# A change to a kernel

A Trainium2 kernel in raw Bass. Each change is traced through the code before it is run; then its result is given, and at the end why.

## The inputs

From the reference program:

~~~python
kernel_name = 'mk_recurrent_d2_jaxref_r8_80c78b'
~~~

The reference program's inputs, by name, type and shape:

~~~text
L0_attn_x: float32 [1, 1024, 256]
L0_attn_Wq: float32 [256, 256]
L0_attn_bq: float32 [256]
L0_attn_Wk: float32 [256, 256]
L0_attn_bk: float32 [256]
L0_attn_Wv: float32 [256, 256]
L0_attn_bv: float32 [256]
L0_attn_Wo: float32 [256, 256]
L0_attn_bo: float32 [256]
L0_ffn_wq_gate: int32 [704, 256]
L0_ffn_s_gate: float32 [704]
L0_ffn_wq_up: int32 [704, 256]
L0_ffn_s_up: float32 [704]
L0_ffn_wq_down: int32 [256, 704]
L0_ffn_s_down: float32 [256]
L1_attn_Wq: float32 [256, 2048]
L1_attn_Wk: float32 [256, 512]
L1_attn_Wv: float32 [256, 512]
L1_attn_Wo: float32 [2048, 256]
L1_ffn_Wr: float32 [8, 256]
L1_ffn_Wg: float32 [8, 176, 256]
L1_ffn_Wu: float32 [8, 176, 256]
L1_ffn_Wd: float32 [8, 256, 176]
L1_ffn_Wsg: float32 [352, 256]
L1_ffn_Wsu: float32 [352, 256]
L1_ffn_Wsd: float32 [256, 352]
~~~

## The kernel

This version passes the check below. Parts that the changes do not touch are left out, as marked.

~~~python
from contextlib import ExitStack
import numpy as np
import concourse.bass as bass
from concourse import mybir
F32, F32R = mybir.dt.float32, mybir.dt.float32r
F16, BF16, I32 = mybir.dt.float16, mybir.dt.bfloat16, mybir.dt.int32
ALU = mybir.AluOpType
ACT = mybir.ActivationFunctionType
AX = mybir.AxisListType
P = 128
T = 1024
D = 256
NT = T // P
NK = D // P
HALF = 512
NC = T // HALF
# ... lines 17 to 24 left out
KV1, GH1, DH1 = 4, 4, 128
# ... lines 26 to 31 left out
GWCOLS1 = NK * (GH1 * P + P + P)
def chunks_of(i):
    return (i * P + P + HALF - 1) // HALF
def chunks_before(units, tile_of):
    before = [0]
    for u in range(units):
        before.append(before[-1] + chunks_of(tile_of(u)))
# ... lines 39 to 51 left out
    def sem(self, name):
        return self.stack.enter_context(self.nc.semaphore(self.tag + name))
class Count:
    def __init__(self, sem, per):
        self.sem, self.per = sem, per
    def prime(self, eng):
        eng.sem_inc(self.sem, self.per)
    def at(self, g, n):
        return g * self.per + (self.per + n)
def f32(ap):
    return ap.bitcast(F32)
# ... lines 63 to 70 left out
def layer_norm(nc, tag, x_tok, xn_hi, xn_lo, ident, loads, side_jobs=None):
    with Scope(nc, tag) as s:
# ... lines 73 to 82 left out
        sd_done, norm_done = s.sem("ln_sd_done"), s.sem("ln_norm_done")
        xT_ready, hi_done, lo_done = s.sem("ln_xT_ready"), s.sem("ln_hi_done"), s.sem("ln_lo_done")
        with nc.Block() as block:
# ... lines 86 to 95 left out
            def _(dve):
# ... lines 97 to 108 left out
                dve.tensor_tensor(y[:, 1, :], y[:, 0, :], y[:, 0, :], ALU.mult).then_inc(small_done, 1)
                dve.wait_ge(small_done, 3)
                dve.tensor_tensor(y[:, 2, :], y[:, 1, :], ve[:, :], ALU.mult).then_inc(small_done, 1)
                dve.wait_ge(small_done, 4)
                dve.tensor_scalar(y[:, 1, :], y[:, 2, :], -0.5, 1.5, ALU.mult, ALU.add)\
                   .then_inc(small_done, 1)
                dve.wait_ge(small_done, 5)
                dve.tensor_tensor(rstd[:, :], y[:, 0, :], y[:, 1, :], ALU.mult).then_inc(small_done, 1)
                dve.wait_ge(small_done, 6)
                for t in range(NT):
                    dve.tensor_scalar(xn[:, t, :], x_tok[:, t, :], mv[:, t, 0:1], rstd[:, t:t + 1],
                                      ALU.subtract, ALU.mult).then_inc(norm_done, 1)
# ... lines 121 to 129 left out
            def _(pe):
                if loads:
                    pe.wait_ge(loaded, 16 * len(loads))
                for t in range(NT):
                    pe.wait_ge(norm_done, t + 1)
# ... lines 135 to 147 left out
def project0(nc, xn_hi, xn_lo, w_hi, w_lo, bias, rope_c, rope_s, ident, qT, kT, v3):
    QK = 2 * H0 * DH0
    with Scope(nc) as s:
# ... lines 151 to 164 left out
        with nc.Block() as block:
# ... lines 166 to 190 left out
            def _(dve):
                for t in range(NT):
# ... lines 193 to 204 left out
                    def table(tab, lo):
                        v = tab[:, t, :, lo::2] if lo is not None else tab[:, t, :, :]
                        n = DH0 // 2 if lo is not None else DH0
                        return v.unsqueeze(2).broadcast_to([P, 2, H0, n])
                    dve.tensor_tensor(y1, x, table(rope_c, None), ALU.mult).then_inc(rope_step, 1)
                    dve.tensor_tensor(y2[:, :, :, 0::2], x[:, :, :, 1::2], table(rope_s, 0),
                                      ALU.mult).then_inc(rope_step, 1)
                    dve.tensor_tensor(y2[:, :, :, 1::2], x[:, :, :, 0::2], table(rope_s, 1),
                                      ALU.mult).then_inc(rope_step, 1)
                    dve.wait_ge(rope_step, 4 * t + 3)
                    dve.tensor_tensor(rot[:, t % 2, :], t1[:, :], t2[:, :], ALU.add).then_inc(rope_step, 1)
                    for a, z in enumerate((zq, zk)):
                        r = rot[:, t % 2, a * D:a * D + D].rearrange("p (h d) -> p h d", h=H0)\
                            .unsqueeze(2).broadcast_to([P, H0, 2, DH0])
# ... lines 219 to 239 left out
            def _(act):
                for t in range(NT + 1):
                    if t < NT:
# ... lines 243 to 245 left out
                        for a, z in enumerate((zq, zk)):
                            r = rot[:, t % 2, a * D:a * D + D].rearrange("p (h d) -> p h d", h=H0)\
                                .unsqueeze(2).broadcast_to([P, H0, 2, DH0])
# ... lines 249 to 257 left out
def attention0(nc, qT, kT, v3, ident, ident_bf, mask, att):
    PER = 2 * NT * GH0
    tile_of = lambda u: u // GH0 % NT
    before = chunks_before(PER, tile_of)
    CH = before[-1]
    RING = 3
    with Scope(nc) as s:
# ... lines 265 to 267 left out
        prob = s.sb("a0_prob", [P, RING, T], F32)
# ... lines 269 to 272 left out
        rinv = s.sb("a0_rinv", [P, 2, GH0], F32)
# ... lines 274 to 277 left out
        zeroed = s.sem("a0_zeroed")
        staged = [s.sem(f"a0_staged{b}") for b in range(2)]
        scores_ready, max_done, exp_done = s.sem("a0_scores_ready"), s.sem("a0_max_done"), s.sem("a0_exp_done")
        pT_ready, hi_done, lo_done = s.sem("a0_pT_ready"), s.sem("a0_hi_done"), s.sem("a0_lo_done")
        o_ready, o_taken, rinv_done, out_done = (s.sem("a0_o_ready"), s.sem("a0_o_taken"),
                                                 s.sem("a0_rinv_done"), s.sem("a0_out_done"))
        NSTAGE = 2 * (GH0 // 2) + 1 + 1
        with nc.Block() as block:
            @block.sync
            def _(sp):
                sp.wait_ge(zeroed, 4)
# ... lines 289 to 306 left out
            def _(pool):
                for b in range(2):
                    for e in range(2):
                        rows = slice(64 - 64 * e, 128 - 64 * e)
                        pool.memset(f32(qs[b][rows, e::2, :]), 0.0).then_inc(zeroed, 1)
            @block.tensor
            def _(pe):
                with pe.Fori(0, 2, 1) as g:
                    for step in range(PER + 5):
                        if step < PER:
                            u = step
                            i, h, b = tile_of(u), u % GH0, u // (PER // 2)
# ... lines 319 to 321 left out
                            if u >= 2:
                                pe.wait_ge(exp_done, g * PER + (u - 1))
# ... lines 324 to 330 left out
                        if 3 <= step < PER + 3:
                            u = step - 3
                            i = tile_of(u)
                            pe.wait_ge(exp_done, g * PER + (u + 1))
                            for c in range(chunks_of(i)):
# ... lines 336 to 339 left out
                                for j in js:
                                    last = pe.transpose(X[m % 2][:, (j % 4) * P:(j % 4) * P + P],
                                                        prob[:, u % RING, j * P:j * P + P], ident[:, :])
                                last.then_inc(pT_ready, 1)
                        if step >= 5:
                            u = step - 5
                            i, h, b = tile_of(u), u % GH0, u // (PER // 2)
# ... lines 347 to 360 left out
            def _(act):
                with act.Fori(0, 2, 1) as g:
                    for step in range(PER + 3):
                        if 1 <= step < PER + 1:
                            u = step - 1
                            i = tile_of(u)
# ... lines 367 to 370 left out
                            act.activation(prob[:, u % RING, 0:n], S[u % 2][:, 0:n], ACT.Exp,
                                           bias=neg_max[:, u % 8:u % 8 + 1],
                                           accum_out=sums[:, u // GH0 % 4, u % GH0:u % GH0 + 1])\
                               .then_inc(exp_done, 1)
                        if step >= 3:
                            u = step - 3
                            i = tile_of(u)
# ... lines 378 to 387 left out
            def _(dve):
                with dve.Fori(0, 2, 1) as g:
                    for step in range(PER + 9):
                        if step < PER:
                            u = step
                            n = (tile_of(u) + 1) * P
# ... lines 394 to 396 left out
                        if 3 <= step < PER + 3:
                            u = step - 3
                            i = tile_of(u)
# ... lines 400 to 408 left out
                        if step >= 9 and step % GH0 == 1:
# ... lines 410 to 413 left out
                            dve.reciprocal(rinv[:, r % 2, :], sums[:, r % 4, :]).then_inc(rinv_done, 1)
# ... lines 415 to 418 left out
                            dve.wait_ge(rinv_done, g * done + (r + 1))
                            dve.wait_ge(o_taken, g * done + (r + 1))
                            dve.tensor_tensor(
# ... lines 422 to 424 left out
                                rinv[:, r % 2, :].unsqueeze(2).broadcast_to([P, GH0, DH0]),
                                ALU.mult).then_inc(out_done, 1)
def project_out0(nc, att, wo_hi, wo_lo, bo, ident, sT):
    with Scope(nc) as s:
# ... lines 429 to 431 left out
        acc = [s.ps(f"o0_acc{c}", [P, 2 * HALF]) for c in range(NC)]
        aT_ready, hi_done, lo_done, y_ready, y_done = (
            s.sem("o0_aT_ready"), s.sem("o0_hi_done"), s.sem("o0_lo_done"), s.sem("o0_y_ready"), s.sem("o0_y_done"))
        with nc.Block() as block:
            @block.tensor
            def _(pe):
# ... lines 438 to 443 left out
                for c in range(NC):
                    pe.wait_ge(lo_done, NK * (c + 1))
                    sl = slice(c * HALF, c * HALF + HALF)
                    for m in range(NK):
                        three_pass(pe, acc[c][:, m * HALF:m * HALF + HALF],
                                   [(wo_hi[:, k, m * P:m * P + P], wo_lo[:, k, m * P:m * P + P],
# ... lines 450 to 461 left out
            def _(dve):
# ... lines 463 to 471 left out
                for c in range(NC):
                    for m in range(NK):
                        n += 1
                        dve.wait_ge(y_ready, n)
                        dve.tensor_scalar(sT[:, m, c * HALF:c * HALF + HALF],
                                          acc[c][:, m * HALF:m * HALF + HALF],
                                          bo[:, m:m + 1], None, ALU.add).then_inc(y_done, 1)
def gated_ffn(nc, tag, tiles, weights, cols, offset, scales, down_scale, xn_hi, xn_lo, gate_hi, gT,
              side_loads=None, side_jobs=None):
    routed = gate_hi is not None
    with Scope(nc) as s:
# ... lines 483 to 495 left out
        acc = [s.ps(f"{tag}_acc{c}", [P, HALF]) for c in range(NK * NC)]
# ... lines 497 to 504 left out
        zeroed, opened, all_down, g_done = (s.sem(f"{tag}_zeroed"), s.sem(f"{tag}_opened"),
                                            s.sem(f"{tag}_all_down"), s.sem(f"{tag}_g_done"))
        NL = 2 if scales is not None else 1
        passes = tiles // 2
        half = lambda c: slice(c * HALF, c * HALF + HALF)
        def w(t, part, k):
            at = (part * NK + k) * P
            return t[:, at:at + P]
        def down(pe, b, stop):
            for c in range(NC):
                for m in range(NK):
                    cut = slice(m * P, m * P + P)
                    last = three_pass(pe, acc[m * NC + c][:, :],
# ... lines 518 to 520 left out
        with nc.Block() as block:
            @block.sync
            def _(sp):
                sp.dma_start(raw[0][:, :], weights[0, :, :]).then_inc(loaded[0], 16)
                if scales is not None:
# ... lines 526 to 528 left out
                with sp.Fori(0, passes, 1) as g:
                    for b in range(2):
                        n = 1 - b
                        sp.wait_ge(wd_lo_done[n].sem, wd_lo_done[n].at(g, b))
                        sp.dma_start(raw[n][:, :], weights[g * 2 + (b + 1), :, :]).then_inc(loaded[n], 16)
                        if scales is not None:
                            sp.wait_ge(h_done[n].sem, h_done[n].at(g, NC * b))
                            sp.dma_start(sc[n][:, :], scales[g * 2 + (b + 1), :, :]).then_inc(loaded[n], 16)
            @block.gpsimd
            def _(pool):
                for t in (h_hi, h_lo, wd_hi, wd_lo):
                    pool.memset(f32(t[1][:, :]), 0.0).then_inc(zeroed, 1)
# ... lines 541 to 543 left out
            def _(pe):
                pe.wait_ge(zeroed, 4)
                for b in range(2):
                    down_done[b].prime(pe)
                for a in acc:
# ... lines 549 to 551 left out
                with pe.Fori(0, passes, 1) as g:
                    for b in range(2):
# ... lines 554 to 559 left out
                        for c in range(NC):
                            pe.wait_ge(h_done[1 - b].sem, h_done[1 - b].at(g, c + 1 if b else 0))
# ... lines 562 to 570 left out
                        pe.wait_ge(wd_lo_done[1 - b].sem, wd_lo_done[1 - b].at(g, b))
                        pe.wait_ge(h_lo_done[1 - b].sem, h_lo_done[1 - b].at(g, NC * b))
                        down(pe, 1 - b, False).then_inc(down_done[1 - b].sem, 1)
                pe.wait_ge(wd_lo_done[1].sem, wd_lo_done[1].at(passes - 1, 1))
                pe.wait_ge(h_lo_done[1].sem, h_lo_done[1].at(passes - 1, NC))
                down(pe, 1, True).then_inc(all_down, 1)
            @block.scalar
            def _(act):
# ... lines 579 to 583 left out
                with act.Fori(0, passes, 1) as g:
                    for b in range(2):
                        for c in range(NC):
                            act.wait_ge(gate_ready[b], g * NC + (c + 1))
                            act.wait_ge(h_done[1 - b].sem, h_done[1 - b].at(g, c + 1 if b else 0))
                            act.activation(sg[:, c, :], G[c][:, :], ACT.Silu,
                                           **({"scale": sc[b][:, 0:1]} if scales is not None else {}))\
                               .then_inc(silu_done[b], 1)
                            if c == 0:
                                act.wait_ge(down_done[b].sem, down_done[b].at(g, b))
# ... lines 594 to 598 left out
                        for c in range(NC):
                            act.wait_ge(h_done[b].sem, h_done[b].at(g, c + 1))
# ... lines 601 to 603 left out
                for m in range(NK):
                    for c in range(NC):
                        act.activation(gT[:, m, half(c)], acc[m * NC + c][:, :], ACT.Silu,
                                       **({"scale": down_scale[:, m:m + 1]} if down_scale is not None else {}))\
                           .then_inc(g_done, 1)
            @block.vector
            def _(dve):
# ... lines 611 to 618 left out
                with dve.Fori(0, passes, 1) as g:
                    for b in range(2):
                        for c in range(NC):
# ... lines 622 to 629 left out
                            dve.wait_ge(h_hi_done[1 - b].sem, h_hi_done[1 - b].at(g, c + 1 if b else 0))
                            dve.wait_ge(h_lo_done[1 - b].sem, h_lo_done[1 - b].at(g, c + 1 if b else 0))
                            if routed:
                                dve.tensor_tensor(h1[:, c, :], U[c][:, :], sg[:, c, :], ALU.mult)\
# ... lines 634 to 636 left out
                                dve.tensor_tensor(hh[:, c, :], G[c][:, :], h1[:, c, :], ALU.mult)\
                                   .then_inc(h_done[b].sem, 1)
                            else:
                                dve.scalar_tensor_tensor(hh[:, c, :], U[c][:, :], sc[b][:, 1:2], sg[:, c, :],
                                                         ALU.mult, ALU.mult).then_inc(h_done[b].sem, 1)
                        for c in range(NC):
                            dve.wait_ge(h_hi_done[b].sem, h_hi_done[b].at(g, c + 1))
                            dve.tensor_tensor(h_lo[b][:, half(c)], hh[:, c, :], f32(h_hi[b][:, half(c)]),
                                              ALU.subtract).then_inc(h_lo_done[b].sem, 1)
def combine0(nc, xT, sT, gT, ident, x_tok):
    with Scope(nc) as s:
# ... lines 648 to 651 left out
        with nc.Block() as block:
            @block.vector
            def _(dve):
                for c in range(NC):
                    sl = slice(c * HALF, c * HALF + HALF)
                    dve.tensor_tensor(prod[:, :, sl], sT[:, :, sl], gT[:, :, sl], ALU.mult)\
# ... lines 658 to 678 left out
def route1(nc, xn_hi, xn_lo, wr, earlier, ident, gate_hi):
    E = 16
    with Scope(nc) as s:
# ... lines 682 to 692 left out
        wr_hi_done, step, act_step = s.sem("r1_wr_hi_done"), s.sem("r1_step"), s.sem("r1_act_step")
        logits_ready, lt_ready, wt_ready = s.sem("r1_logits_ready"), s.sem("r1_lt_ready"), s.sem("r1_wt_ready")
        zeroed, g_hi_done = s.sem("r1_zeroed"), s.sem("r1_g_hi_done")
        with nc.Block() as block:
            @block.gpsimd
            def _(pool):
                pool.memset(f32(gate_hi[:, :]), 0.0).then_inc(zeroed, 1)
                pool.memset(wt[:, :, E1:E1 + 1], 1.0).then_inc(zeroed, 1)
                pool.memset(wt[:, :, E1 + 1:E], 0.0).then_inc(zeroed, 1)
            @block.scalar
            def _(act):
# ... lines 704 to 710 left out
                act.wait_ge(zeroed, 3)
# ... lines 712 to 716 left out
            def _(pe):
# ... lines 718 to 729 left out
                pe.wait_ge(zeroed, 3)
# ... lines 731 to 735 left out
            def _(dve):
# ... lines 737 to 743 left out
                wide = lambda v: v.unsqueeze(2).broadcast_to([P, NT, E1])
# ... lines 745 to 751 left out
                dve.reciprocal(rank[:, 0, 0:NT], sm[:, :]).then_inc(step, 1)
                done(5)
                dve.tensor_tensor(e[:, 2, :, :], e[:, 1, :, :], wide(rank[:, 0, 0:NT]), ALU.mult)\
                   .then_inc(step, 1)
                done(6)
                this = e[:, 2, :, :].unsqueeze(3).broadcast_to([P, NT, E1, E1])
                other = e[:, 2, :, :].unsqueeze(2).broadcast_to([P, NT, E1, E1])
                c4 = lambda n: cmp[:, n, :, :].rearrange("p t (a b) -> p t a b", a=E1)
                dve.tensor_tensor(c4(0), other, this, ALU.is_gt).then_inc(step, 1)
                dve.tensor_tensor(c4(1), other, this, ALU.is_equal).then_inc(step, 1)
                done(8)
                dve.tensor_tensor(cmp[:, 2, :, :], cmp[:, 1, :, :],
                                  earlier[:, :].unsqueeze(1).broadcast_to([P, NT, E1 * E1]), ALU.mult)\
                   .then_inc(step, 1)
                done(9)
                dve.tensor_tensor(cmp[:, 1, :, :], cmp[:, 0, :, :], cmp[:, 2, :, :], ALU.add)\
                   .then_inc(step, 1)
                done(10)
                dve.tensor_reduce(rank[:, 0, :].rearrange("p (t e) -> p t e", t=NT), c4(1), AX.X, ALU.add)\
                   .then_inc(step, 1)
                done(11)
                dve.tensor_scalar(rank[:, 1, :], rank[:, 0, :], float(TOPK) - 0.5, None, ALU.is_lt)\
                   .then_inc(step, 1)
                done(12)
                dve.tensor_tensor(wt[:, :, 0:E1], e[:, 2, :, :],
                                  rank[:, 1, :].rearrange("p (t e) -> p t e", t=NT), ALU.mult)\
                   .then_inc(step, 1)
                for c in range(NC):
                    sl = slice(c * HALF, c * HALF + HALF)
                    dve.wait_ge(g_hi_done, c + 1)
                    dve.tensor_tensor(gate_hi[32:32 + E, sl], WT[c][0:E, :], f32(gate_hi[0:E, sl]),
                                      ALU.subtract).then_inc(step, 1)
def attention1(nc, xn_hi, xn_lo, raw, w_hi, w_lo, w_qkv, w_out, rope_c, rope_s, ident, ident_bf, mask, acc):
    PER = NT * GH1
    PAIRS = PER // 2
    tile_of = lambda u: u // GH1
    FIRST = NT // NC * GH1
    NH = GH1 + 2
    NP = NH * NC
    RH = GH1 + 1
    QC = RH * NC
    head_of = lambda n: (GH1, *range(GH1), GH1 + 1)[n % NH]
    bank_of = lambda n: n % 4 if n < NH else 3 - 2 * (n % 2)
    chunk_at = lambda u: chunks_before(PER, tile_of)[u] + (1 if u < FIRST else NC)
    CH = chunk_at(PER)
    V_CHUNK = (0, chunk_at(FIRST) - 1)
    chunk_in_step = lambda step: NH + step // 2 if step % 2 == 0 and 0 <= step < 2 * NH else None
    RP, RX = 3, 2
    with Scope(nc) as s:
        zero = s.sb("a1_zero", [P, 1], F32)
        wo_hi = s.sb("a1_wo_hi", [P, GH1, D], F32R)
        wo_lo = s.sb("a1_wo_lo", [P, GH1, D], F32R)
        q_hi = s.sb("a1_q_hi", [P, GH1 + 1, T], F32R)
        q_lo = s.sb("a1_q_lo", [P, GH1 + 1, T], F32R)
        vT = s.sb("a1_vT", [P, T], F32)
        v_hi = s.sb("a1_v_hi", [P, T], F32R)
        v_lo = s.sb("a1_v_lo", [P, T], F32R)
        swapped = s.sb("a1_swapped", [P, 2, HALF], F32)
        t1 = s.sb("a1_t1", [P, 2, HALF], F32)
        t2 = s.sb("a1_t2", [P, 2, HALF], F32)
        rot = s.sb("a1_rot", [P, 2, HALF], F32)
        prob = s.sb("a1_prob", [P, RP, T], F32)
        p_hi = s.sb("a1_p_hi", [P, RX, NT, 2, P], F32R)
        p_lo = s.sb("a1_p_lo", [P, RX, NT, 2, P], F32R)
        o_hi = s.sb("a1_o_hi", [P, GH1, HALF], F32R)
        o_lo = s.sb("a1_o_lo", [P, GH1, HALF], F32R)
        neg_max = s.sb("a1_neg_max", [P, 8], F32)
        sums = s.sb("a1_sums", [P, 8], F32)
        rinv = s.sb("a1_rinv", [P, 8], F32)
        S = [s.ps(f"a1_S{b}", [P, 2 * HALF]) for b in range(2)]
        X = [s.ps(f"a1_X{b}", [P, HALF]) for b in range(2)]
        O = [s.ps(f"a1_O{b}", [P, HALF]) for b in range(2)]
        proj = [S[n // 2][:, (n % 2) * HALF:(n % 2) * HALF + HALF] for n in range(4)]
        loaded, w_step = s.sem("a1_loaded"), Count(s.sem("a1_w_step"), 4)
        proj_ready, swap_done, terms_done, rot_done = (Count(s.sem("a1_proj_ready"), NP), s.sem("a1_swap_done"),
                                                       s.sem("a1_terms_done"), s.sem("a1_rot_done"))
        q_hi_done, q_lo_done = s.sem("a1_q_hi_done"), s.sem("a1_q_lo_done")
        vT_done = s.sem("a1_vT_done")
        scores_ready, max_done, exp_done = s.sem("a1_scores_ready"), s.sem("a1_max_done"), s.sem("a1_exp_done")
        rinv_done, norm_done = s.sem("a1_rinv_done"), s.sem("a1_norm_done")
        x_ready, hi_done, lo_done = s.sem("a1_x_ready"), s.sem("a1_hi_done"), s.sem("a1_lo_done")
        o_ready, o_hi_done, o_lo_done = s.sem("a1_o_ready"), s.sem("a1_o_hi_done"), Count(s.sem("a1_o_lo_done"), PAIRS)
        y_ready, y_done = Count(s.sem("a1_y_ready"), NC * NK), Count(s.sem("a1_y_done"), NC * NK)
        zeroed = s.sem("a1_zeroed")
        with nc.Block() as block:
            @block.sync
            def _(sp):
                with sp.Fori(0, KV1, 1) as g:
                    sp.wait_ge(w_step.sem, w_step.at(g, 0))
                    sp.dma_start(raw[:, 0:GH1 * D], w_out[g, :, :]).then_inc(loaded, 16)
                    sp.wait_ge(w_step.sem, w_step.at(g, 2))
# ... lines 843 to 853 stand in the diff
                    pool.tensor_tensor(hi, raw[:, 0:n], zero[:, :].broadcast_to([P, n]), ALU.add)\
                        .then_inc(w_step.sem, 1)
# ... lines 856 to 867 stand in the diff
                    pool.wait_ge(loaded, g * 32 + 32)
                    pool.wait_ge(proj_ready.sem, proj_ready.at(g, NP))
                    split(flat(w_hi[:, :, :]), flat(w_lo[:, :, :]), GWCOLS1, 2)
            @block.tensor
            def _(pe):
                proj_ready.prime(pe)
                y_ready.prime(pe)
                def project(n):
                    m, sl = head_of(n), slice(n // NH * HALF, n // NH * HALF + HALF)
                    three_pass(pe, proj[bank_of(n)],
                               [(w_hi[:, k, m * P:m * P + P], w_lo[:, k, m * P:m * P + P],
                                 xn_hi[:, k, sl], xn_lo[:, k, sl]) for k in range(NK)])\
                        .then_inc(proj_ready.sem, 1)
                def transpose_v(c):
                    pe.wait_ge(vT_done, g * NC + (c + 1))
                    if c:
                        pe.wait_ge(lo_done, g * CH + (V_CHUNK[c] - 1))
                    for j in range(4):
                        t = 4 * c + j
                        last = pe.transpose(X[V_CHUNK[c] % 2][:, j * P:j * P + P], vT[:, t * P:t * P + P],
                                            ident[:, :])
                    last.then_inc(x_ready, 1)
                def project_out(m):
                    three_pass(pe, O[m][:, :],
# ... lines 892 to 906 stand in the diff
                    for step in range(PER + 6):
                        if step < PER:
                            u = step
                            i, h = tile_of(u), u % GH1
                            n, rows = (i + 1) * P, slice(i * P, i * P + P)
                            if u >= 2:
                                pe.wait_ge(exp_done, g * PER + (u - 1))
                            if u == FIRST:
                                pe.wait_ge(q_lo_done, g * QC + QC)
                                pe.wait_ge(vT_done, g * NC + NC)
                            for a in range(0, n, HALF):
                                e = min(a + HALF, n)
                                three_pass(pe, S[u % 2][:, a:e],
                                           [(q_hi[:, h, rows], q_lo[:, h, rows],
                                             q_hi[:, GH1, a:e], q_lo[:, GH1, a:e])], stop=e != n)
                            pe.matmul(S[u % 2][:, n - P:n], ident_bf[:, :], mask[:, :], start=False,
                                      stop=True).then_inc(scores_ready, 1)
                        if step == 0:
# ... lines 925 to 930 stand in the diff
                            pe.wait_ge(norm_done, g * PER + (u + 1))
                            for c in range(chunks_of(i)):
                                m = chunk_at(u) + c
                                if m >= 2:
                                    pe.wait_ge(lo_done, g * CH + (m - 1))
                                for j in range(4 * c, min(4 * c + 4, i + 1)):
                                    last = pe.transpose(X[m % 2][:, (j % 4) * P:(j % 4) * P + P],
                                                        prob[:, u % RP, j * P:j * P + P], ident[:, :])
                                last.then_inc(x_ready, 1)
                        if step == FIRST + 5:
                            pe.wait_ge(o_lo_done.sem, o_lo_done.at(g, PAIRS // 2))
                            pe.wait_ge(w_step.sem, w_step.at(g, 2))
                            for m in range(NK):
                                project_out(m)
                        if 5 <= step < PER + 5 and step % 2 == 1:
                            p = (step - 5) // 2
                            i = tile_of(2 * p)
                            pe.wait_ge(lo_done, g * CH + chunk_at(2 * p + 1) + chunks_of(i))
                            if p % 8 >= 2:
                                pe.wait_ge(o_lo_done.sem, o_lo_done.at(g, p - 1))
                            else:
                                pe.wait_ge(y_done.sem, y_done.at(g, p % 8 + 1 + (NK if p >= 8 else 0)))
                            three_pass(pe, O[p % 2][:, 0:2 * P],
                                       [(v_hi[:, j * P:j * P + P], v_lo[:, j * P:j * P + P],
                                         p_hi[:, p % RX, j].rearrange("p h c -> p (h c)"),
                                         p_lo[:, p % RX, j].rearrange("p h c -> p (h c)"))
                                        for j in range(i + 1)]).then_inc(o_ready, 1)
                        n = chunk_in_step(step)
                        if n is not None:
                            if n == NH + 1:
                                pe.wait_ge(vT_done, g * NC + 1)
                            if n >= NH + 2:
# ... lines 963 to 968 stand in the diff
            @block.scalar
            def _(act):
                def exchange(n):
                    act.wait_ge(proj_ready.sem, proj_ready.at(g, n + 1))
                    c, r = n // NH, n - n // NH
                    if head_of(n) > GH1:
                        act.activation(vT[:, c * HALF:c * HALF + HALF], proj[bank_of(n)], ACT.Copy)\
                           .then_inc(vT_done, 1)
                        return
                    if r >= 2:
                        act.wait_ge(terms_done, g * 2 * QC + 2 * (r - 2) + 2)
                    for e in range(2):
                        act.activation(swapped[64 * e:64 * e + 64, r % 2, :],
                                       proj[bank_of(n)][64 - 64 * e:128 - 64 * e, :], ACT.Copy)\
                           .then_inc(swap_done, 1)
                def q_high(n):
                    m, c, r = head_of(n), n // NH, n - n // NH
                    if m > GH1:
                        return
                    act.wait_ge(rot_done, g * QC + (r + 1))
                    act.activation(q_hi[:, m, c * HALF:c * HALF + HALF], rot[:, r % 2, :],
                                   ACT.Copy, scale=SCALE1 if m < GH1 else 1.0).then_inc(q_hi_done, 1)
                def v_high(c):
                    act.wait_ge(x_ready, g * CH + (V_CHUNK[c] + 1))
                    act.activation(v_hi[:, c * HALF:c * HALF + HALF], X[V_CHUNK[c] % 2][:, :], ACT.Copy)\
                       .then_inc(hi_done, 1)
                with act.Fori(0, KV1, 1) as g:
                    for n in range(NH + 1):
                        if n < NH:
                            exchange(n)
                        if n >= 1:
                            q_high(n - 1)
                    for step in range(PER + 5):
                        if step == 1:
                            v_high(0)
                        if step == FIRST + 3:
                            v_high(1)
                        if 1 <= step < PER + 1:
                            u = step - 1
                            n = (tile_of(u) + 1) * P
                            act.wait_ge(max_done, g * PER + (u + 1))
                            if u >= RP:
                                act.wait_ge(x_ready, g * CH + chunk_at(u - RP) + chunks_of(tile_of(u - RP)))
                            act.activation(prob[:, u % RP, 0:n], S[u % 2][:, 0:n], ACT.Exp,
                                           bias=neg_max[:, u % 8:u % 8 + 1],
                                           accum_out=sums[:, u % 8:u % 8 + 1]).then_inc(exp_done, 1)
                        if 3 <= step < PER + 3:
                            u = step - 3
                            i, p = tile_of(u), u // 2
                            if p >= RX:
                                act.wait_ge(o_ready, g * PAIRS + (p - RX + 1))
                            for c in range(chunks_of(i)):
                                m = chunk_at(u) + c
                                js = slice(4 * c, min(4 * c + 4, i + 1))
                                act.wait_ge(x_ready, g * CH + (m + 1))
                                act.activation(p_hi[:, p % RX, js, u % 2, :],
# ... lines 1025 to 1031 stand in the diff
                            act.activation(prob[:, u % RP, 0:n], prob[:, u % RP, 0:n], ACT.Copy,
                                           scale=rinv[:, u % 8:u % 8 + 1]).then_inc(norm_done, 1)
                        if step >= 6 and step % 2 == 0:
                            p = (step - 6) // 2
                            i, h = tile_of(2 * p), 2 * p % GH1
                            act.wait_ge(o_ready, g * PAIRS + (p + 1))
                            if p % 8 == 0:
                                act.wait_ge(y_ready.sem, y_ready.at(g, NC * NK if p else NK))
                            act.activation(o_hi[:, h:h + 2, (i % 4) * P:(i % 4) * P + P],
                                           O[p % 2][:, 0:2 * P].rearrange("p (h c) -> p h c", h=2),
                                           ACT.Copy).then_inc(o_hi_done, 1)
                        if chunk_in_step(step - 1) is not None:
                            exchange(chunk_in_step(step - 1))
                        if chunk_in_step(step - 3) is not None:
# ... lines 1046 to 1051 stand in the diff
                def rope_terms(n):
                    m, c, r = head_of(n), n // NH, n - n // NH
                    if m > GH1:
                        return
                    sl, b = slice(c * HALF, c * HALF + HALF), r % 2
                    dve.wait_ge(swap_done, g * 2 * QC + 2 * r + 2)
                    if r >= 2:
                        dve.wait_ge(rot_done, g * QC + (r - 1))
                    dve.tensor_tensor(t1[:, b, :], proj[bank_of(n)], rope_c[:, sl], ALU.mult)\
                       .then_inc(terms_done, 1)
                    dve.tensor_tensor(t2[:, b, :], swapped[:, b, :], rope_s[:, sl], ALU.mult)\
                       .then_inc(terms_done, 1)
                def add_y(g, c, m):
                    n = (NK if c == 0 else 0) + m
                    at = acc[:, m, c * HALF:c * HALF + HALF]
                    dve.wait_ge(y_ready.sem, y_ready.at(g, n + 1))
                    dve.wait_ge(y_done.sem, y_done.at(g, n))
                    dve.tensor_tensor(at, O[m][:, :], at, ALU.add).then_inc(y_done.sem, 1)
                def q_low(n):
                    m, c, r = head_of(n), n // NH, n - n // NH
                    if m > GH1:
                        return
                    sl = slice(c * HALF, c * HALF + HALF)
                    dve.wait_ge(q_hi_done, g * QC + (r + 1))
                    dve.scalar_tensor_tensor(q_lo[:, m, sl], rot[:, r % 2, :],
                                             SCALE1 if m < GH1 else 1.0, f32(q_hi[:, m, sl]),
                                             ALU.mult, ALU.subtract).then_inc(q_lo_done, 1)
                def v_low(c):
                    sl = slice(c * HALF, c * HALF + HALF)
                    dve.wait_ge(hi_done, g * CH + (V_CHUNK[c] + 1))
                    dve.tensor_tensor(v_lo[:, sl], X[V_CHUNK[c] % 2][:, :], f32(v_hi[:, sl]), ALU.subtract)\
                       .then_inc(lo_done, 1)
                with dve.Fori(0, KV1, 1) as g:
                    for n in range(NH + 1):
                        if n < NH:
                            rope_terms(n)
                        if n >= 1:
                            q_low(n - 1)
                    for m in range(NK):
                        add_y(g, 1, m)
                    for step in range(PER + 6):
                        if 2 <= step < PER + 2:
                            u = step - 2
                            dve.wait_ge(exp_done, g * PER + (u + 1))
                            dve.reciprocal(rinv[:, u % 8:u % 8 + 1], sums[:, u % 8:u % 8 + 1])\
                               .then_inc(rinv_done, 1)
                        if step < PER:
                            u = step
                            n = (tile_of(u) + 1) * P
                            dve.wait_ge(scores_ready, g * PER + (u + 1))
                            dve.tensor_reduce(neg_max[:, u % 8:u % 8 + 1], S[u % 2][:, 0:n], AX.X,
                                              ALU.max, negate=True).then_inc(max_done, 1)
                        if step == 1:
                            v_low(0)
                        if step == FIRST + 3:
                            v_low(1)
                        if 3 <= step < PER + 3:
                            u = step - 3
                            i, p = tile_of(u), u // 2
                            for c in range(chunks_of(i)):
                                m = chunk_at(u) + c
                                js = slice(4 * c, min(4 * c + 4, i + 1))
                                dve.wait_ge(hi_done, g * CH + (m + 1))
                                dve.tensor_tensor(p_lo[:, p % RX, js, u % 2, :],
                                                  X[m % 2][:, 0:(js.stop - js.start) * P]
                                                  .rearrange("p (a c) -> p a c", c=P),
                                                  f32(p_hi[:, p % RX, js, u % 2, :]),
                                                  ALU.subtract).then_inc(lo_done, 1)
                        if 6 <= step < PER + 5 and step % 2 == 0:
                            p = (step - 6) // 2
                            i, h = tile_of(2 * p), 2 * p % GH1
                            sl = slice((i % 4) * P, (i % 4) * P + P)
                            dve.wait_ge(o_hi_done, g * PAIRS + (p + 1))
                            dve.tensor_tensor(o_lo[:, h:h + 2, sl],
                                              O[p % 2][:, 0:2 * P].rearrange("p (h c) -> p h c", h=2),
                                              f32(o_hi[:, h:h + 2, sl]), ALU.subtract)\
                               .then_inc(o_lo_done.sem, 1)
                        if chunk_in_step(step - 1) is not None:
                            rope_terms(chunk_in_step(step - 1))
                        if chunk_in_step(step - 3) is not None:
                            q_low(chunk_in_step(step - 3))
                        if step == FIRST + 5:
# ... lines 1134 to 1137 left out
def combine1(nc, xT, sT, gT, out):
    with Scope(nc) as s:
# ... lines 1140 to 1142 left out
        with nc.Block() as block:
            @block.vector
            def _(dve):
                for k in range(NK):
                    dve.tensor_tensor(prod[:, k, :], sT[:, k, :], gT[:, k, :], ALU.mult)\
# ... lines 1148 to 1157 left out
def build(nc, a):
    with Scope(nc) as s:
# ... lines 1160 to 1170 left out
        wo_hi = s.sb("wo_hi", [P, NK, D], F32R)
        wo_lo = s.sb("wo_lo", [P, NK, D], F32R)
        split = s.sem("w0_split")
        with Scope(nc) as s0:
# ... lines 1175 to 1177 left out
            with Scope(nc) as s1:
# ... lines 1179 to 1194 left out
                def split_weights(pool, loaded):
# ... lines 1196 to 1199 left out
                    for src, hi, lo in ((w0, w0_hi, w0_lo), (wo, wo_hi, wo_lo)):
# ... lines 1201 to 1210 left out
            project_out0(nc, att, wo_hi, wo_lo, bo, ident, sT)
# ... lines 1212 to 1217 left out
        with Scope(nc) as s1:
            raw = s1.sb("wqkv_raw", [P, GWCOLS1], F32)
            w_hi = s1.sb("wqkv_hi", [P, NK, (GH1 + 2) * P], F32R)
            w_lo = s1.sb("wqkv_lo", [P, NK, (GH1 + 2) * P], F32R)
# ... lines 1222 to 1243 left out
def _constants():
# ... lines 1245 to 1261 left out
    c["earlier"] = np.broadcast_to((b < e).astype(f).reshape(1, -1), (P, E1 * E1)).copy()
# ... lines 1263 to 1279 left out
def kernel(**inputs):
# ... lines 1281 to 1301 left out
    q = x["L1_attn_Wq"].reshape(NK, P, KV1, GH1 * DH1)
# ... lines 1303 to 1306 left out
    arrays["wo1"] = np.ascontiguousarray(
        x["L1_attn_Wo"].reshape(KV1, GH1, P, D).transpose(0, 2, 1, 3).reshape(KV1, P, GH1 * D))
# ... lines 1309 to 1316 left out
~~~

## The check

Each version is built for the chip and then run in the instruction-level simulator with its race detector on. The run must end, and the outputs must be finite and agree with the reference within bounds. A version can fail by a data race, a semaphore race, a deadlock, NaN or inf, wrong values, a read of memory that it has not written, or a refusal by the build. The simulator fills memory that was never written with NaN and refuses most reads of bytes that still belong to an earlier tile. The race detector takes semaphore waits and drains, with what follows from them, as order. Queue order serves between TensorE's matmuls and transposes, except in the row-tile case below; on another engine it does not order a compute instruction's write after an earlier compute instruction's read, whatever the distance. It also counts as data races, when nothing orders them, two engines on one PSUM bank and 32-partition quadrant, reads included; two matmuls from different row tiles of one tiling mode into one bank and quadrant; and two Pool instructions in which different Q7 cores both read or both write the same 16 partitions, the cores being counted from each operand's start partition. A wait on an engine's compute instruction covers its earlier compute instructions. Most reads of SBUF or PSUM bytes last written under another tensor's name are refused, padding included.

## Change 1, to the kernel above

~~~diff
--- before.py
+++ after.py
@@ -843,11 +843,8 @@
                     sp.dma_start(raw[:, :], w_qkv[g + 1, :, :]).then_inc(loaded, 16)
             @block.gpsimd
             def _(pool):
-                pool.memset(acc[:, :, :], 0.0).then_inc(zeroed, 1)
                 pool.memset(zero[:, :], 0.0).then_inc(zeroed, 1)
-                for t in (o_hi, o_lo, wo_hi, wo_lo):
-                    pool.memset(f32(t[:, :, :]), 0.0).then_inc(zeroed, 1)
-                pool.wait_ge(zeroed, 6)
+                pool.wait_ge(zeroed, 1)
                 w_step.prime(pool)
                 flat = lambda v: v.rearrange("p a b -> p (a b)")
                 def split(hi, lo, n, done):
@@ -856,12 +853,25 @@
                     pool.wait_ge(w_step.sem, w_step.at(g, done + 1))
                     pool.tensor_tensor(lo, raw[:, 0:n], f32(hi), ALU.subtract).then_inc(w_step.sem, 1)
                 with pool.Fori(0, KV1, 1) as g:
-                    for r in range(QC):
+                    def rope_sum(r):
                         pool.wait_ge(terms_done, g * 2 * QC + 2 * r + 2)
                         if r >= 2:
                             pool.wait_ge(q_lo_done, g * QC + (r - 1))
                         pool.tensor_tensor(rot[:, r % 2, :], t1[:, r % 2, :], t2[:, r % 2, :], ALU.add)\
                             .then_inc(rot_done, 1)
+                    def divide(u):
+                        n = (tile_of(u) + 1) * P
+                        pool.wait_ge(rinv_done, g * PER + (u + 1))
+                        pool.tensor_tensor(prob[:, u % RP, 0:n], prob[:, u % RP, 0:n],
+                                           rinv[:, u % 8:u % 8 + 1].broadcast_to([P, n]), ALU.mult)\
+                            .then_inc(norm_done, 1)
+                    for r in range(RH):
+                        rope_sum(r)
+                    for step in range(2, FIRST + 2):
+                        n = chunk_in_step(step - 1)
+                        if n is not None and head_of(n) <= GH1:
+                            rope_sum(n - n // NH)
+                        divide(step - 2)
                     pool.wait_ge(loaded, g * 32 + 16)
                     pool.wait_ge(y_ready.sem, y_ready.at(g, NK))
                     split(flat(wo_hi[:, :, :]), flat(wo_lo[:, :, :]), GH1 * D, 0)
@@ -892,15 +902,14 @@
                                [(wo_hi[:, h, m * P:m * P + P], wo_lo[:, h, m * P:m * P + P],
                                  o_hi[:, h, :], o_lo[:, h, :]) for h in range(GH1)])\
                         .then_inc(y_ready.sem, 1)
+                for n in range(4):
+                    project(n)
                 pe.wait_ge(zeroed, 6)
                 with pe.Fori(0, KV1, 1) as g:
-                    pe.wait_ge(w_step.sem, w_step.at(g, 0))
-                    for n in range(NH):
-                        if n >= 4:
-                            pe.wait_ge(terms_done, g * 2 * QC + 2 * (n - 4) + 1)
-                        if n == 4:
-                            pe.wait_ge(o_lo_done.sem, o_lo_done.at(g, 0))
-                            project_out(0)
+                    pe.wait_ge(o_lo_done.sem, o_lo_done.at(g, 0))
+                    project_out(0)
+                    for n in range(4, NH):
+                        pe.wait_ge(terms_done, g * 2 * QC + 2 * (n - 4) + 1)
                         project(n)
                     project_out(1)
                     pe.wait_ge(q_lo_done, g * QC + RH)
@@ -925,6 +934,11 @@
                             transpose_v(0)
                         if step == FIRST + 3:
                             transpose_v(1)
+                        if step == PER + 2:
+                            pe.wait_ge(w_step.sem, w_step.at(g, 4))
+                            pe.wait_ge(exp_done, g * PER + PER)
+                            project(0)
+                            project(1)
                         if 3 <= step < PER + 3:
                             u = step - 3
                             i = tile_of(u)
@@ -963,6 +977,8 @@
                                 r = n - 2 - n // NH
                                 pe.wait_ge(terms_done, g * 2 * QC + 2 * r + 1)
                             project(n)
+                    for n in (2, 3):
+                        project(n)
                 pe.wait_ge(o_lo_done.sem, o_lo_done.at(KV1, 0))
                 for m in range(NK):
                     project_out(m)
@@ -1025,7 +1041,7 @@
                                                X[m % 2][:, 0:(js.stop - js.start) * P]
                                                .rearrange("p (a c) -> p a c", c=P),
                                                ACT.Copy).then_inc(hi_done, 1)
-                        if 2 <= step < PER + 2:
+                        if FIRST + 2 <= step < PER + 2:
                             u = step - 2
                             n = (tile_of(u) + 1) * P
                             act.wait_ge(rinv_done, g * PER + (u + 1))
@@ -1046,6 +1062,8 @@
                             q_high(chunk_in_step(step - 3))
             @block.vector
             def _(dve):
+                for t in (acc, o_hi, o_lo, wo_hi, wo_lo):
+                    dve.memset(t[:, :, :] if t is acc else f32(t[:, :, :]), 0.0).then_inc(zeroed, 1)
                 dve.wait_ge(zeroed, 6)
                 y_done.prime(dve)
                 o_lo_done.prime(dve)
~~~

### Trace

1. Hunks in order.
- Pool loses the memsets of `acc`, `o_hi`, `o_lo`, `wo_hi`, `wo_lo`. It keeps the one of `zero`, and its wait becomes `pool.wait_ge(zeroed, 1)`.
- Pool's rope sums are split into `rope_sum(r)`, partly interleaved with a new `divide(u)` on `prob` and `rinv`, which increments `norm_done`.
- PE runs `project(0..3)` before the loop, starts the loop with `project_out(0)`, and then runs `project(4..5)`.
- At `step == PER + 2` PE projects 0 and 1 for the next trip, banks S[0].
- After the steps PE projects 2 and 3, banks S[1].
- ACT scales `prob` only from `FIRST + 2`.
- DVE takes over the five memsets, each incrementing `zeroed`, ahead of `dve.wait_ge(zeroed, 6)`.

2. Constants. GH1 = 4, so NH = 6, RH = 5, QC = 10, NC = 2, NP = 12, PER = 32. FIRST = 8 // 2 * 4 = 16. `head_of` runs 4, 0, 1, 2, 3, 5 over n % 6. `chunk_in_step(s)` is 6 + s // 2 for even s from 0 to 10, giving n = 6 to 11.

3. The `zeroed` semaphore. The increments are now one from Pool (`pool.memset(zero[:, :], 0.0).then_inc(zeroed, 1)`) and five from DVE (`dve.memset(...).then_inc(zeroed, 1)`). The total is 6. PE and DVE wait for 6, so all increments are needed there and both waits are exact. Pool waits for 1. Is that one necessarily Pool's own? DVE waits for nothing before its first memset in this block, and Pool for nothing before its own. The two engines run in parallel, with no edge between them. If DVE's memset of `acc` lands first, the value is 1 while `zero` is unwritten, and Pool's wait passes. No line orders DVE's increments after Pool's wait. So the wait can be met by different increments: a semaphore race, present in the code on every schedule. `acc` being a longer memset than `zero` makes one order likely but does not order anything.

4. Does that also expose `zero`? Its reader is `split`, which follows `pool.wait_ge(y_ready.sem, y_ready.at(g, NK))`. PE reaches that count only after its `zeroed >= 6`, which includes Pool's memset. The data in `zero` is therefore ordered; only the semaphore wait is ambiguous.

5. Rope sums in Pool, trip g = 0. `for r in range(RH)` does r = 0 to 4. Then `for step in range(2, FIRST + 2)` evaluates `chunk_in_step(step - 1)` at arguments 1 to 16. Even arguments 2, 4, 6, 8, 10 give n = 7, 8, 9, 10, 11. n = 11 has head 5 and is skipped. `rope_sum(n - n // NH)` thus gets r = 6, 7, 8, 9. Where is r = 5? It belongs to n = 6, from argument 0, which needs step 1, and the range starts at 2. `head_of(6)` is 4, which is not above GH1, so it is a real key chunk. ACT runs `exchange(6)` and DVE `rope_terms(6)` at step 1. Sum 5 is never issued, and Pool makes 9 increments of `rot_done` where consumers expect 10.

6. Following that. `q_high(6)` waits `rot_done >= 6`. Sum 6 supplies it: its waits are `terms_done >= 14` and `q_lo_done >= 5`, both reachable. ACT then reads `rot` slot 1, which still holds sum 3, so the key would be wrong. Sum 7 waits `q_lo_done >= 6`, sum 8 for 7, sum 9 for 8, each reached by counts shifted by one. `q_high(10)` has r = 9 and waits `rot_done >= 10` at ACT step 11. Only 9 increments exist in the trip and no further sum comes before trip 1. Pool's later `divide` needs `rinv_done`, which needs ACT's exps, so ACT stops and the rest starves. This is a certain deadlock, if the run gets that far.

7. `norm_done` from two engines. Pool supplies u = 0 to 15, ACT u = 16 to 31. Can ACT's u = 16 meet PE's wait for 16? At ACT step 18 the block for u = 15 comes first, with `act.wait_ge(x_ready, g * CH + (m + 1))`. PE increments that only after `norm_done >= 16`, so Pool's sixteen precede ACT's first. In the next trip Pool's divide needs `rinv_done` beyond g * 32, after ACT's last scaled tile is consumed. Closed by that `x_ready` wait.

8. `divide` operands. `prob` and `rinv` are SBUF F32, so Pool may access them; the Trainium skill's PSUM page bars only PSUM from Pool. `rinv_done` follows DVE's `exp_done` wait, so exp's write is ordered. ACT's overwrite of the slot waits for `x_ready` of u - RP, which follows Pool's `norm_done`. Closed.

9. PE prefetch. Before the loop four projections write the four halves of S; ACT reads them after `proj_ready`. In trip 0 `proj_ready` reaches 12 + 4, then 8 more in the loop gives 24, which is `proj_ready.at(0, 12)`, Pool's gate before it splits `w_hi`. PE then waits `w_step.at(g, 4)` before `project(0)`, with `exp_done` at PER covering the S readers. Projections 2 and 3 follow the same waits in PE order. These counts agree.

10. DVE memsets write `acc`, `o_hi`, `o_lo`, `wo_hi`, `wo_lo`. PE's first `project_out(0)` stands after `zeroed >= 6`; Pool's `split` into `wo_hi` stands after `y_ready`, which follows from it; DVE's `add_y` stands after its own wait. The first projections, before that wait, read only `w_hi`, `w_lo`, `xn_hi`, `xn_lo`. No data race here.

11. Weighing. Two certain faults stand. The wait on `zeroed` at 1, open to Pool's or DVE's increments, is met at the start of this block, before any loop trip. The missing sum for r = 5 stalls ACT at step 11 of trip 0, well after. With the race detector on, the forecast is a semaphore race first; a deadlock would be the result if the detector let the wait on `zeroed` through.

Verdict before the run: it fails with a semaphore race (chance of passing: 2 in 100).

### Result

The version failed with a semaphore race.

~~~text
SemaphoreRace: Pool (I-5201) waits for semaphore $243 a1_zeroed >= 1, which can be met by Pool (I-5199) (incremented it to 1) and also by DVE (I-7114) (incremented it to 2), DVE (I-7115) (incremented it to 3): on hardware the wait may pass after either.
~~~

## Trying a fix

Step 3 found it: Pool's wait on `a1_zeroed` >= 1 can be met by its own memset of `zero` (I-5199) or by DVE's memsets, here I-7114 and I-7115. Waiting for all six removes the choice. Step 5's missing sum, r = 5, is mended too.

~~~diff
--- before.py
+++ after.py
@@ -845,5 +845,5 @@
             def _(pool):
                 pool.memset(zero[:, :], 0.0).then_inc(zeroed, 1)
-                pool.wait_ge(zeroed, 1)
+                pool.wait_ge(zeroed, 6)
                 w_step.prime(pool)
                 flat = lambda v: v.rearrange("p a b -> p (a b)")
@@ -868,9 +868,10 @@
                     for r in range(RH):
                         rope_sum(r)
-                    for step in range(2, FIRST + 2):
+                    for step in range(1, FIRST + 2):
                         n = chunk_in_step(step - 1)
                         if n is not None and head_of(n) <= GH1:
                             rope_sum(n - n // NH)
-                        divide(step - 2)
+                        if step >= 2:
+                            divide(step - 2)
                     pool.wait_ge(loaded, g * 32 + 16)
                     pool.wait_ge(y_ready.sem, y_ready.at(g, NK))
~~~

One Pool and five DVE increments make exactly 6, and DVE issues its memsets before any wait, so Pool's wait is unambiguous and reachable. Starting at step 1 adds sum 5 before `divide(0)`; `rot_done` then gains 10 a trip. Its `terms_done` count of 12 comes from step 1 work that needs no division. The remaining risk is an ordering fault among the prefetched projections or the `norm_done` increments shared by Pool and ACT. Chance of passing: 85 in 100.

The patched version passed the check.

The pass shows the two hunks working together in the simulator; neither was tested alone, and the patched version was not run on a chip. The first hunk cures the fault but adds more order than needed: `zero` needs only Pool's own memset. `w_step.prime(pool)`, and with it SP's first load in this block, now waits for DVE's five memsets. PE's and DVE's waits for 6 already need every increment, so neither needs mending.

## Why change 1 failed

The deciding rule, which the check applies and the code's counts bear out: an increment that a wait did not count is safe when ordered after the wait or after the increments it counted. DVE's memsets were ordered after neither. Before the change all six increments were Pool's and its wait asked for all six.

The hidden second fault has the plainer rule that a wait cannot end when its count exceeds the value that the semaphore can reach with every increment that can still come.

On a chip the wait could pass early, but by the code no data suffers from it. `split` reads `zero` only after `y_ready`, which PE raises after `zeroed` >= 6, Pool's memset included. The missing rope sum would, by the code, hang this version on a chip anyway; that was not run.

The trace in hindsight. Step 3 decided it and holds. Step 4's claim that `zero` stays ordered holds in the code. Steps 5 and 6 also recount: `range(2, FIRST + 2)` omits n = 6, so Pool makes 9 `rot_done` increments against the 10 that `q_high(10)` needs; that deadlock was not run. Its pass in the simulator agrees with steps 7 to 10 on `norm_done`, `divide`, the prefetch and the DVE memsets, whose lines it keeps.

To carry over. When some of the increments of one semaphore move to another engine, recount each wait on it: a wait below the total may be met by the wrong increment, and is safe from that when each one that it does not count is ordered after the wait or after the increments that it counts.
